# A change to a kernel

A Trainium2 kernel in raw Bass for eight cores. Each change is traced through the code before it is run; then its result is given, and at the end why.

## The inputs

From the reference program:

~~~python
kernel_name = 'mk_sandwich_d1_jaxref_1024_862c37'
def setup_inputs(seed: int = 0):
    np.random.seed(seed)
    _w = jnp.asarray
    def _L0_attn_setup():
        import jax, jax.numpy as jnp
        import numpy as np
        B, T = (4, 4096)
        D_MODEL, N_HEADS = (1024, 16)
        N_SINKS, WINDOW = (4, 512)
        D_HEAD = D_MODEL // N_HEADS
        key = jax.random.key(seed)
        k1, k2, k3, k4, k5 = jax.random.split(key, 5)
        s = D_MODEL ** (-0.5)
        x = jax.random.normal(k1, (B, T, D_MODEL), dtype=jnp.float32)
        Wq = jax.random.normal(k2, (D_MODEL, D_MODEL), dtype=jnp.float32) * s
        Wk = jax.random.normal(k3, (D_MODEL, D_MODEL), dtype=jnp.float32) * s
        Wv = jax.random.normal(k4, (D_MODEL, D_MODEL), dtype=jnp.float32) * s
        Wo = jax.random.normal(k5, (D_MODEL, D_MODEL), dtype=jnp.float32) * s
        return {'x': x, 'Wq': Wq, 'Wk': Wk, 'Wv': Wv, 'Wo': Wo}
    _L0_attn_in = _L0_attn_setup()
    def _L0_ffn_setup():
        import jax, jax.numpy as jnp
        import numpy as np
        def _bitlinear(x, w_latent):
            scale = jax.lax.stop_gradient(jnp.clip(jnp.mean(jnp.abs(w_latent), axis=1, keepdims=True), 1e-05, None))
            tern = jnp.clip(jnp.round(w_latent / scale), -1.0, 1.0)
            w = w_latent + jax.lax.stop_gradient(tern - w_latent)
            return x @ (w * scale).T
        key = jax.random.key(seed)
        ks = jax.random.split(key, 6)
        dim, hidden, rank = (1024, 4096, 16)
        B, S = (4, 4096)
        x = jax.random.normal(ks[0], (B, S, dim), dtype=jnp.float32)
        w_fc = 0.02 * jax.random.normal(ks[1], (hidden, dim), dtype=jnp.float32)
        w_proj = 0.02 * jax.random.normal(ks[2], (dim, hidden), dtype=jnp.float32)
        u = 0.02 * jax.random.normal(ks[3], (hidden, rank), dtype=jnp.float32)
        v = 0.02 * jax.random.normal(ks[4], (rank, dim), dtype=jnp.float32)
        fast_b = jax.random.normal(ks[5], (rank, rank), dtype=jnp.float32)
        gate = jnp.float32(0.05)
        return {'x': x, 'fast_b': fast_b, 'w_fc': w_fc, 'w_proj': w_proj, 'u': u, 'v': v, 'gate': gate}
    _L0_ffn_in = _L0_ffn_setup()
    _d = {
        "L0_attn_x": _L0_attn_in["x"],
        "L0_attn_Wq": _L0_attn_in["Wq"],
        "L0_attn_Wk": _L0_attn_in["Wk"],
        "L0_attn_Wv": _L0_attn_in["Wv"],
        "L0_attn_Wo": _L0_attn_in["Wo"],
        "L0_ffn_fast_b": _L0_ffn_in["fast_b"],
        "L0_ffn_w_fc": _L0_ffn_in["w_fc"],
        "L0_ffn_w_proj": _L0_ffn_in["w_proj"],
        "L0_ffn_u": _L0_ffn_in["u"],
        "L0_ffn_v": _L0_ffn_in["v"],
        "L0_ffn_gate": _L0_ffn_in["gate"],
    }
    _x0 = _d["L0_attn_x"]
    _d["L0_attn_x"] = jax.random.normal(jax.random.fold_in(jax.random.key(seed), 1), (2, 16384, 1024), dtype=_x0.dtype)
    del _x0
    return _d
~~~

## The kernel

This version passes the check below. Parts that the changes do not touch are left out, as marked.

~~~python
import numpy as np
from contextlib import ExitStack
import concourse.bass as bass
import concourse.mybir as mybir
from concourse.bass_utils import run_bass_kernel_spmd
F32 = mybir.dt.float32
BF16 = mybir.dt.bfloat16
FP8 = mybir.dt.float8e4
AF = mybir.ActivationFunctionType
ALU = mybir.AluOpType
AX = mybir.AxisListType
B, T, D = 2, 16384, 1024
HF, R = 4096, 16
NH, DH, SINKS, WIN, CTX = 16, 64, 4, 512, 516
# ... lines 15 to 19 left out
TOK = NIN + NACT
EPS = 1e-5
NEG = -1.0e9
TT = 512
NTILE = TOK // TT
NSUB = TT // 128
NI = TOK // 128
ROWB = TOK - 256
DCN = D // 128
HCN = HF // 128
# ... lines 30 to 48 left out
for c in range(24):
    CHUNKS[37 + 11 * c // 16 if c < 16 else 17 + 2 * c if c < 20 else 36 + c
           ].append(c)
# ... lines 52 to 59 left out
T_LAST = T_QUAD + 4 * QSTEPS
T_WO = T_LAST + 3
T_NORM = T_WO + 4
STEP_S = {3: 0, 6: 1, 8: 2, 10: 3}
# ... lines 64 to 72 stand in the diff
          (ALU.subtract, (0, 1), (1, 1)),
          (None, (1, 1), None),
          (ALU.add, (1, 0), (1, 1)),
# ... lines 76 to 85 stand in the diff
    return 2 * product(j, p) + pr + 1
def build_nc():
    nc = bass.Bass("TRN2", target_bir_lowering=False,
                   dynamic_dma_scratch_size=8192)
# ... lines 90 to 107 left out
    t_bc = nc.dram_tensor("bc", [NPROD * 128, HF * 2], FP8, kind="Internal")
    t_out = nc.dram_tensor("out", [TOK, D], F32, kind="ExternalOutput")
    with ExitStack() as octx:
        sbuf = lambda n, s, dt: octx.enter_context(nc.sbuf_tensor(n, s, dt))
        s_fc = sbuf("Sfc", [128, DCN * HF], BF16)
        s_pj = sbuf("Spj", [128, HCN * D], FP8)
        hsc2 = sbuf("hsc2", [128, NFU], F32)
        oscb = sbuf("oscb", [128, D], F32)
        cvec = sbuf("cvecs", [128, 8], F32)
        identb = sbuf("identb", [128, 128], BF16)
        identf = sbuf("identf", [128, 128], F32)
        r2 = sbuf("r2", [128, HCN * TT], BF16)
        xnT = sbuf("xnT", [128, DCN * TT], BF16)
        xs = [sbuf(f"xs{i}", [128, D], F32) for i in range(2)]
        xn = [sbuf(f"xn{i}", [128, D], BF16) for i in range(2)]
        rpp = [sbuf(f"rpp{i}", [128, TT], F32) for i in range(2)]
        c21 = [sbuf(f"c21{i}", [128, 512], F32) for i in range(2)]
        st6 = sbuf("st6", [128, 12], F32)
        s2 = sbuf("s2", [128, 24], F32)
        mv1 = sbuf("mv1", [128, 2 * NI], F32)
        mv2 = sbuf("mv2", [128, 2 * NI], F32)
        lv1 = sbuf("lv1", [128, NI], F32)
        lv2 = sbuf("lv2", [128, NI], F32)
# ... lines 131 to 136 stand in the diff
        rthr = sbuf("rthr", [128, NFU], F32)
        xy = [sbuf(f"xy{i}", [128, D], F32) for i in range(4)]
        with ExitStack() as rctx:
            r2b = rctx.enter_context(
                nc.sbuf_tensor("r2b", [128, HCN * TT], BF16))
        with ExitStack() as pctx:
# ... lines 143 to 151 left out
            stg = xy + [psb(f"stg{i}", [128, D], F32) for i in range(3)] + xs
# ... lines 153 to 155 left out
        with ExitStack() as actx:
# ... lines 157 to 175 left out
            with ExitStack() as lctx:
                lsb = lambda n, s, dt: lctx.enter_context(
                    nc.sbuf_tensor(n, s, dt))
                lrow = lsb("lrow", [128, D], F32)
                lnb = lsb("lnb", [128, D], BF16)
            with ExitStack() as kctx:
                ksb = lambda n, s, dt: kctx.enter_context(
                    nc.sbuf_tensor(n, s, dt))
# ... lines 184 to 212 left out
        yy = xy[2:4]
# ... lines 214 to 241 left out
        def xn_of(i):
            return xne[i - 6] if i in (6, 7) else xn[i % 2][:]
# ... lines 244 to 247 left out
        sem = lambda n: octx.enter_context(nc.semaphore(n))
# ... lines 249 to 257 left out
        d_xs = [sem("d_xs0"), sem("d_xs1")]
        d_xt = [sem("d_xt0"), sem("d_xt1")]
# ... lines 260 to 310 left out
        p_fc = sem("p_fc")
# ... lines 312 to 315 left out
        v_x1 = sem("v_x1")
        a_x1 = sem("a_x1")
        v_xn = sem("v_xn")
        p_xt = sem("p_xt")
# ... lines 320 to 323 left out
        v_y2 = sem("v_y2")
        a_y2 = sem("a_y2")
# ... lines 326 to 330 left out
        d_st = [sem(f"d_st{i}") for i in range(NSTAGE)]
        d_ring = [sem(f"d_ring{i}") for i in range(NRING)]
# ... lines 333 to 340 left out
        a_m4 = sem("a_m4")
        v_t11 = sem("v_t11")
        v_t22 = sem("v_t22")
        v_c12 = sem("v_c12")
# ... lines 345 to 350 stand in the diff
        @block.sync
        def _(sync):
            def turned(m):
                if m in BY_PE:
# ... lines 355 to 373 left out
            def load(dst, i, landed):
                if i >= NI - 2:
                    sync.wait_ge(d_xaw, 32)
                if i == NI - 1:
                    sync.dma_start(dst[:], t_xa[0:128, :]).then_inc(landed,
                                                                    16)
                    return
                sync.dma_start(dst[:], t_x[i * 128:(i + 1) * 128, :]
                               ).then_inc(landed, 16)
                if i == NI - 2:
                    sync.wait_ge(landed, 16 * (i // 2 - 2 if landed is d_xs[0]
                                               else i // 2 + 1))
                    sync.dma_start(dst[0:1, :], t_xa[128:129, :]
                                   ).then_inc(landed, 16)
            def turn(i):
                s = i % NSUB
# ... lines 390 to 404 stand in the diff
                               ).then_inc(d_out[i % 2], 16)
                if i + 2 < NI:
                    load(xr[i % 2], i + 2, d_xr[i % 2])
            def combined(j, p):
                m = product(j, p)
                if m >= NPROD * (NTILE - 2):
                    return
                if m < NPROD:
                    sync.wait_ge(d_st[STAGED[m][0]], 16 * STAGED[m][1])
                if m >= NRING:
                    sync.wait_ge(p_pr, 2 * (m - NRING) + 2)
                p = m % NPROD
                sync.dma_start(s_pj[:, (m % NRING) * 2 * HF:
                                    (m % NRING + 1) * 2 * HF],
                               t_bc[p * 128:(p + 1) * 128, :]
                               ).then_inc(d_ring[m % NRING], 16)
            def attend(t):
                q, s = divmod(t - T_QUAD, QSTEPS)
                if 0 <= q < 4 and s in STEP_D:
                    h = 4 * q + STEP_D[s]
                    sync.wait_ge(v_pn, h + 1)
                    if h > 0:
                        sync.wait_ge(p_o, h)
                    else:
                        sync.wait_ge(v_pad, 1)
                    sync.dma_start_transpose(
                        PT[:].rearrange("p (c t) -> p c t", t=128), Pb[:]
                    ).then_inc(d_pt, 16)
            load(xs[0], 0, d_xs[0])
            wload(0)
            load(xs[1], 1, d_xs[1])
# ... lines 436 to 444 left out
            sync.wait_ge(v_xn, 1)
            wload(7)
            sync.wait_ge(v_xn, 2)
            wload(8)
            for m in range(NUNIT):
# ... lines 450 to 457 left out
                if m == USERS[7][-1]:
                    load(xs[0], 8, d_xs[0])
                if m == USERS[8][-1]:
                    load(xs[1], 9, d_xs[1])
                if m == USERS[1][-1]:
                    load(xr[1], 1, d_xr[1])
                if m == USERS[0][-1]:
# ... lines 465 to 484 stand in the diff
                    sync.wait_ge(p_pj, 4 * NSUB)
                    sync.wait_ge(v_bc, 5)
                    sync.wait_ge(a_bc, 2)
                    for p in range(NRING):
                        combined(2, p)
                else:
# ... lines 491 to 506 stand in the diff
                sync.wait_ge(v_out, NI + half)
                sync.dma_start(t_out[TOK - 128:TOK, cols], yy[1][:, cols]
                               ).then_inc(d_out[1], 16)
            sync.wait_ge(d_out[0], 16 * (NI // 2))
            sync.wait_ge(d_out[1], 16 * (NI // 2) + 16)
        @block.gpsimd
        def _(gp):
# ... lines 514 to 522 left out
            def combined(p):
                k = STAGED[p][0]
                src = (xnT[:] if k == 0 else r2[:, (k - 1) * HF:k * HF])
                gp.dma_start(t_bc[p * 128:(p + 1) * 128, :],
                             src.bitcast(FP8)).then_inc(d_st[k], 16)
            own = [0]
            def settled(inst):
                own[0] += 1
                inst.then_inc(g_own, 1)
                gp.wait_ge(g_own, own[0])
            def group(g):
                gp.wait_ge(a_abs, GRP * g + GRP)
                c = slice(GRP * g, GRP * g + GRP)
                if g < NFU // GRP:
                    settled(gp.tensor_scalar(thr[:, c], wsum[:, c], 0.5 / D,
                                             0.5e-5, ALU.mult, ALU.max))
                    gp.tensor_tensor(hsc2[:, c], thr[:, c], thr[:, c],
                                     ALU.mult)
                    gp.tensor_scalar(nthr[:, c], thr[:, c], -1.0, None,
                                     ALU.mult).then_inc(g_thr, 1)
                    settled(gp.tensor_tensor(rthr[:, c], thr[:, c],
# ... lines 544 to 547 left out
                    gp.tensor_tensor(
# ... lines 549 to 552 left out
                        ALU.mult).then_inc(g_us, 1)
                else:
# ... lines 555 to 565 left out
                    gp.tensor_scalar(nthr[:, q:q + 1], thr[:, q:q + 1], -1.0,
                                     None, ALU.mult).then_inc(g_thr, 1)
# ... lines 568 to 617 left out
        def _(te):
            def turn(i):
                te.wait_ge(v_xn, i + 1)
                if 0 < i < NSUB:
                    te.wait_ge(a_xt, i)
                if i == NSUB:
                    te.wait_ge(v_lr, NFU)
                if i == 2:
                    te.wait_ge(a_ut, 1)
                for dc in range(DCN):
                    tr = te.transpose(turn_bank(i)[:, dc * 128:dc * 128 + 128],
                                      xn_of(i)[:, dc * 128:dc * 128 + 128],
                                      identb[:])
                tr.then_inc(p_xt, 1)
# ... lines 632 to 636 left out
            def rows_in(j):
# ... lines 638 to 641 left out
                te.wait_ge(d_xt[0], 32 * (j - 1))
                te.wait_ge(d_xt[1], 32 * (j - 1))
            def fc(j, hc):
# ... lines 645 to 670 left out
                mm.then_inc(p_fc, 1)
# ... lines 672 to 699 left out
            def prod(j, p, pr):
                m = product(j, p)
                lhs = (xsl, qa, xsl, qb, qd, xsl, qc)[p]
                if pr == 0:
                    te.wait_ge(d_ring[m % NRING], 16 * (m // NRING + 1))
# ... lines 705 to 925 left out
            def attend(t):
                if 1 <= t <= NG:
                    ln_turn(t - 1)
                elif T_QUAD <= t < T_LAST:
                    q, s = divmod(t - T_QUAD, QSTEPS)
                    if s < 2:
                        keys(q, s)
                    elif s == 2:
                        queries(q)
                    elif s in (4, 5):
                        values(q, s - 4)
                    elif s in STEP_S:
                        scores(4 * q + STEP_S[s])
                    elif s in STEP_O:
                        weighted(4 * q + STEP_O[s])
                elif t == T_LAST:
                    row_scores()
                elif t == T_LAST + 1:
                    row_turn()
                elif t == T_LAST + 2:
                    row_weighted()
                elif T_WO <= t < T_WO + 4:
                    outputs(t - T_WO)
# ... lines 949 to 996 left out
            for j in range(NTILE):
                i = NSUB * j
                if j > 1:
                    rows_in(j)
                    for hc in range(HCN):
                        fc(j, hc)
                        if hc % 4 == 3:
                            attend(fc_step(j, hc))
                    for g in range(2 * NPROD):
                        prod(j, *divmod(g, 2))
                        if g in STEP_AFTER:
                            attend(proj_step(j, STEP_AFTER[g]))
# ... lines 1009 to 1013 left out
        def _(sc):
            own = [0]
            def settled(inst):
                own[0] += 1
                inst.then_inc(a_own, 1)
                sc.wait_ge(a_own, own[0])
            def rstd(dst, tmp, var):
                n = var.shape[0]
                settled(sc.activation(tmp, var, AF.Ln, bias=eps_p[0:n, :]))
                return sc.activation(dst, tmp, AF.Exp, scale=-0.5)
            def rstd1(i):
                sc.wait_ge(v_x1, i + 1)
                rstd(rs1[:, i:i + 1], lv1[:, i:i + 1],
                     mv1[:, 2 * i + 1:2 * i + 2]).then_inc(a_x1, 1)
            def rstd2(i):
# ... lines 1029 to 1034 stand in the diff
                sc.activation(xnT3[:, :, s * 128:s * 128 + 128],
                              turn_bank(i).rearrange("p (c t) -> p c t",
                                                     t=128),
                              AF.Copy).then_inc(a_xt, 1)
            def relu(j, hc):
# ... lines 1040 to 1052 left out
                sc.wait_ge(p_fc, n + 1)
                bank = late[hc % 3] if j == 1 else fcb[n % 3][:, 0:TT]
                scale = thr if j == 0 or (j == 1 and hc % 2 == 0) else hsc2
                sc.activation(rpp[n % 2][:], bank, AF.Relu,
                              scale=scale[:, hc:hc + 1]).then_inc(a_rl, 1)
# ... lines 1058 to 1077 left out
            def combine(p, blk):
                _, (e, h), _ = COMBOS[p]
                k, turns = STAGED[p]
                if turns == 2:
                    sc.wait_ge(d_st[k], 16)
                if k > 0:
                    sc.wait_ge(p_pj, 2 * NSUB)
                cs = slice(4 * blk, 4 * blk + 4)
                cp = sc.activation(stage[k][:, cs, :],
                                   spj_even[:, cs, e,
                                            h * 512:h * 512 + 512], AF.Copy,
                                   saturate=False)
                if blk == 3:
                    cp.then_inc(a_bc, 1)
            def first_part(j, pr):
# ... lines 1093 to 1096 left out
                sc.wait_ge(p_pr, groups_to(j, SUM_AD, pr))
# ... lines 1098 to 1100 left out
            def copy_12(j, pr):
                sc.wait_ge(p_pr, groups_to(j, ONLY_A, pr))
                sc.activation(yy[pr][:, high], pbank[2 * ONLY_A + pr],
                              AF.Copy).then_inc(a_m3, 1)
            def copy_21(j, pr):
                if j > 2:
                    sc.wait_ge(v_y21, 2 * (j - 3) + pr + 1)
                sc.wait_ge(p_pr, groups_to(j, ONLY_D, pr))
                sc.activation(c21[pr][:], pbank[2 * ONLY_D + pr],
                              AF.Copy).then_inc(a_m4, 1)
            def evac(n):
                sc.wait_ge(p_un, EVAC[n])
                sc.activation(sfc3[:, :, n * 128:n * 128 + 128],
                              pt[:].rearrange("p (c t) -> p c t", t=128),
                              AF.Copy).then_inc(a_ev, 1)
# ... lines 1116 to 1122 left out
            def out_scale(half):
                sc.wait_ge(p_osc, 4 * half + 4)
                if half == 0:
                    sc.wait_ge(p_xt, 2 * NSUB)
                sc.activation(oscb[:, half * 512:half * 512 + 512],
                              fcb[2][:, 0:512], AF.Copy,
                              scale=8.0).then_inc(a_osc, 1)
            def ut_copy(g):
# ... lines 1131 to 1133 left out
                sc.activation(uTs[0:16, (g % 2) * 512:(g % 2) * 512 + 512],
                              pt[0:16, 0:512], AF.Copy).then_inc(a_ut, 1)
# ... lines 1136 to 1139 left out
            def ln_turned(g):
                n = GROWS[g]
                sc.wait_ge(p_lt, g + 1)
                sc.activation(
                    ctxT3[:, :, g * 128:g * 128 + n],
                    xb[g % 2].rearrange("p (c t) -> p c t", t=128)[:, :, 0:n],
                    AF.Copy).then_inc(a_lt, 1)
# ... lines 1147 to 1176 left out
            def scores(h):
# ... lines 1178 to 1180 left out
                sc.activation(Pb[:, 0:CTX], Sm[:], AF.Exp, scale=0.125,
                              bias=nmx[:, 1:2],
                              accum_out=nmx[:, 2:3]).then_inc(a_e, 1)
            def weighted(h):
                if h % 2 == 1:
                    sc.wait_ge(p_o, h + 1)
                    sc.activation(OT3[:, h // 2, 0:128], xh[1][:, 128:256],
                                  AF.Copy).then_inc(a_o, 1)
            def row_scores():
                sc.wait_ge(v_mx, NH + 1)
                sc.activation(sB[:, 4:8], sB[:, 0:4], AF.Exp, scale=0.125,
                              bias=nmx[0:NH, 1:2],
                              accum_out=nmx[0:NH, 2:3]).then_inc(a_e, 1)
            def row_turn():
                sc.wait_ge(p_bt, 1)
                sc.activation(pBT[:], xb[0][0:SINKS, 0:NH],
                              AF.Copy).then_inc(a_bt, 1)
# ... lines 1198 to 1205 left out
            def outputs(p):
                if p % 2 == 1:
# ... lines 1208 to 1210 left out
                    sc.activation(yB[:, cols], xh[1][0:1, :],
                                  AF.Copy).then_inc(a_wo, 1)
            def attend(t):
# ... lines 1214 to 1249 left out
            settled(sc.activation(lv1[:, 0:1], cvec[:, 0:1], AF.Ln))
            rstd1(0)
            abssum(0)
            sc.wait_ge(d_w, 48)
            sc.activation(fbTg[:], fbTf[:], AF.Copy,
                          scale=gatef[0:16, 0:1]).then_inc(a_fbg, 1)
            rstd1(1)
# ... lines 1257 to 1259 left out
            rstd1(2)
# ... lines 1261 to 1263 left out
            sc.activation(gfold[:], pjp[0:16, :], AF.Copy,
                          scale=0.5).then_inc(a_g, 1)
            ut_copy(0)
            rstd1(3)
# ... lines 1268 to 1273 left out
            for n in range(NUNIT):
# ... lines 1275 to 1281 left out
                if n in STATS:
                    rstd1(STATS[n])
# ... lines 1284 to 1293 left out
                    relu(0, n - 3)
                    square(0, n - 3)
                if n > 1 and n % GRP == 0 and n + 4 < NFU:
                    ut_copy(n // GRP + 1)
# ... lines 1298 to 1348 stand in the diff
            settled(sc.activation(nmean[:, 1:2], nmean[:, 0:1], AF.Copy,
                                  scale=rs2[:, NI - 1:NI]))
            sc.activation(yy[1][:, 512:1024], yy[1][:, 512:1024], AF.Identity,
                          scale=rs2[:, NI - 1:NI],
                          bias=nmean[:, 1:2]).then_inc(a_half, 1)
        @block.vector
        def _(ve):
            own = [0]
            stats_made = [0]
            def settled(inst):
                own[0] += 1
                inst.then_inc(v_own, 1)
                ve.wait_ge(v_own, own[0])
            def rows1(i):
                if i in (2, 3):
                    return x0[i - 2]
                return xe[i - 4] if 4 <= i < 8 else xs[i % 2][:]
            def stats1(i):
                if i in (2, 3):
                    ve.wait_ge(d_x0[i - 2], 16)
                elif 4 <= i < 8:
                    ve.wait_ge(d_xe[i - 4], 16)
                else:
                    ve.wait_ge(d_xs[i % 2], 16 * (1 if i < 2 else i // 2 - 2)
                               + (16 if i == NI - 2 else 0))
                if i > 0:
                    ve.wait_ge(v_x1, i)
                ve.bn_stats(st6[:, 0:6], rows1(i)[:, 0:512])
                settled(ve.bn_stats(st6[:, 6:12], rows1(i)[:, 512:1024]))
                ve.bn_aggr(mv1[:, 2 * i:2 * i + 2], st6[:]).then_inc(v_x1, 1)
            def apply1(i):
# ... lines 1380 to 1395 stand in the diff
                if half == 0 and i > 1:
                    ve.wait_ge(d_out[i % 2], 16 * (i // 2))
                if i < NSUB and half == 0:
                    src = held[i]
                    ve.wait_ge(p_early, i + 1)
                else:
                    src = pjb[i % 2] if i < NSUB else pjb[half]
                    ve.wait_ge(p_pj, n + 1)
                ve.tensor_tensor(yy[i % 2][:, cols], src, oscb[:, cols],
                                 ALU.mult).then_inc(v_y, 1)
                ve.wait_ge(v_y, n + 1)
                stat(i, half)
            def stat(i, half):
                if i > 1:
                    ve.wait_ge(v_y2, i - 1)
                at = 12 * (i % 2) + 6 * half
                stats_made[0] += 1
                ve.bn_stats(s2[:, at:at + 6],
                            yy[i % 2][:, 512 * half:512 * half + 512]
                            ).then_inc(v_st, 1)
            def stats2(i):
                ve.wait_ge(v_st, stats_made[0])
# ... lines 1418 to 1430 stand in the diff
                                 ALU.add).then_inc(v_out, 1)
            def turned(i):
                s = i % NSUB
                ve.wait_ge(p_xt, i + 1)
# ... lines 1435 to 1437 left out
                               ).then_inc(v_xt, 1)
            def last_rows(i):
                ve.wait_ge(v_y2, i + 1)
                ve.tensor_scalar(nmean[:, 0:1], mv2[:, 2 * i:2 * i + 1], -1.0,
                                 None, ALU.mult).then_inc(v_nm, 1)
                ve.wait_ge(d_xr[1], 16 * (i // 2 + 1))
                ve.wait_ge(a_y2, i + 1)
                settled(ve.tensor_scalar(yy[1][:, 0:512], yy[1][:, 0:512],
                                         mv2[:, 2 * i:2 * i + 1],
                                         rs2[:, i:i + 1],
                                         ALU.subtract, ALU.mult))
                for half in range(2):
                    cols = slice(512 * half, 512 * half + 512)
                    if half == 1:
                        ve.wait_ge(a_half, 1)
                    ve.tensor_tensor(yy[1][:, cols], yy[1][:, cols],
                                     xr[1][:, cols], ALU.add
                                     ).then_inc(v_out, 1)
            def square(j, hc):
# ... lines 1457 to 1466 left out
                ve.tensor_tensor(squares(j)[:, hc * TT:(hc + 1) * TT], bank,
                                 rpp[n % 2][:], ALU.mult).then_inc(v_r2, 1)
            def cut(n):
# ... lines 1470 to 1479 left out
                if n < NFU:
                    ve.wait_ge(p_lr, 2 * n + 2)
                    ve.scalar_tensor_tensor(
                        below[n % 2][:], stg[SLOT[n]][:], nthr[:, c:c + 1],
                        (xp, pjp)[n % 2][:], ALU.is_lt,
                        ALU.subtract).then_inc(v_lr, 1)
                    ve.wait_ge(v_lr, n + 1)
                else:
                    settled(ve.tensor_scalar(below[n % 2][:],
# ... lines 1489 to 1493 left out
                ve.scalar_tensor_tensor(dst, stg[SLOT[n]][:],
                                        thr[:, c:c + 1], below[n % 2][:],
                                        ALU.is_gt, ALU.subtract,
                                        saturate=sat).then_inc(v_ab, 1)
            def combine(p, blk):
                op, (e0, h0), (e1, h1) = COMBOS[p]
                k, turns = STAGED[p]
                if p == SUM_AD:
                    ve.wait_ge(p_fc, 2 * HCN)
                else:
                    ve.wait_ge(p_pj, 2 * NSUB)
                if turns == 2:
                    ve.wait_ge(d_st[k], 16)
                cs = slice(4 * blk, 4 * blk + 4)
                made = ve.tensor_tensor(
                    stage[k][:, cs, :],
                    spj_even[:, cs, e0, h0 * 512:h0 * 512 + 512],
                    spj_even[:, cs, e1, h1 * 512:h1 * 512 + 512], op,
                    saturate=False)
                if blk == (2 if p == DIF_CA else 3):
                    made.then_inc(v_bc, 1)
            def sum_ad(j, blk):
# ... lines 1516 to 1519 left out
                ve.wait_ge(v_r2, HCN * (j - 2) + HCN // 2 + 4 * blk + 4)
                ve.tensor_tensor(xsl[:, c, :], qa[:, c, :], qd[:, c, :],
                                 ALU.add).then_inc(v_xs, 1)
            def sum_ab(j, pr):
                t = pair(pr)
                ve.wait_ge(p_pr, groups_to(j, SUM_AD, pr))
                ve.tensor_tensor(xsl[:, :, t], qa[:, :, t], qb[:, :, t],
                                 ALU.add).then_inc(v_xab, 1)
            def dif_bd(j, pr):
                t = pair(pr)
                ve.tensor_tensor(qb[:, :, t], qb[:, :, t], qd[:, :, t],
                                 ALU.subtract).then_inc(v_bd, 1)
            def sum_cd(j, pr):
                t = pair(pr)
                ve.wait_ge(p_pr, groups_to(j, SUM_AB, pr))
                ve.tensor_tensor(xsl[:, :, t], qc[:, :, t], qd[:, :, t],
                                 ALU.add).then_inc(v_xcd, 1)
            def dif_ca(j, pr):
                t = pair(pr)
                ve.tensor_tensor(qc[:, :, t], qc[:, :, t], qa[:, :, t],
                                 ALU.subtract).then_inc(v_ca, 1)
            def add_12(j, pr):
                ve.wait_ge(a_m3, 2 * (j - 2) + pr + 1)
                ve.wait_ge(p_pr, groups_to(j, SUM_AB, pr))
# ... lines 1544 to 1574 left out
            def y12(j, pr):
                ve.wait_ge(v_c12, 2 * (j - 2) + pr + 1)
                settled(ve.tensor_tensor(yy[pr][:, high], yy[pr][:, high],
                                         oscb[:, high], ALU.mult))
                stat(NSUB * j + pr, 1)
# ... lines 1580 to 1584 left out
            def y22(j, pr):
# ... lines 1586 to 1588 left out
                ve.wait_ge(p_pr, groups_to(j, DIF_CA, pr))
# ... lines 1590 to 1596 left out
            def y21(j, pr):
# ... lines 1598 to 1600 left out
                ve.tensor_tensor(yy[pr][:, low], c21[pr][:], oscb[:, low],
                                 ALU.mult).then_inc(v_y21, 1)
# ... lines 1603 to 1616 left out
            def ln_end(g):
# ... lines 1618 to 1621 left out
                ve.tensor_scalar(lnb[0:n, :], crow[g % 2][0:n, :],
                                 amv[0:n, 2 * g:2 * g + 1],
                                 ars[0:n, g:g + 1], ALU.subtract,
                                 ALU.mult).then_inc(v_lnr, 1)
            def scores(h):
# ... lines 1627 to 1633 left out
                ve.tensor_scalar(nmx[:, 1:2], nmx[:, 0:1], 0.125, None,
                                 ALU.mult).then_inc(v_mx, 1)
            def weights_of(h):
# ... lines 1637 to 1641 left out
                ve.tensor_scalar(Pb[:, 0:CTX], Pb[:, 0:CTX], nmx[:, 3:4],
                                 None, ALU.mult).then_inc(v_pn, 1)
            def row_scores():
# ... lines 1645 to 1650 left out
                ve.tensor_scalar(nmx[0:NH, 1:2], nmx[0:NH, 0:1], 0.125, None,
                                 ALU.mult).then_inc(v_mx, 1)
                ve.wait_ge(a_e, NH + 1)
                settled(ve.reciprocal(nmx[0:NH, 3:4], nmx[0:NH, 2:3]))
                ve.tensor_scalar(pB[:], sB[:, 4:8], nmx[0:NH, 3:4], None,
                                 ALU.mult).then_inc(v_pn, 1)
# ... lines 1657 to 1661 left out
            def residual_end(k, y, x):
# ... lines 1663 to 1665 left out
                settled(ve.tensor_scalar(y, y, amv[0:n, 2 * g:2 * g + 1],
                                         ars[0:n, g:g + 1], ALU.subtract,
                                         ALU.mult))
                ve.wait_ge(d_act, 16 * (k + 1))
                ve.tensor_tensor(y, y, x, ALU.add).then_inc(v_att, 1)
            def attend_end(t):
                q, s = divmod(t - T_QUAD, QSTEPS)
                if 0 <= t < NG:
                    ln_end(t)
                elif 0 <= q < 4 and s in STEP_S:
                    weights_of(4 * q + STEP_S[s])
                elif t == T_NORM:
                    residual_end(0, yA, xA)
                elif t == T_NORM + 1:
                    residual_end(1, yB[:], xB)
            def attend(t):
                if 0 <= t < NG:
                    ln(t)
                elif T_QUAD <= t < T_LAST:
                    q, s = divmod(t - T_QUAD, QSTEPS)
                    if s in STEP_S:
                        scores(4 * q + STEP_S[s])
                elif t == T_LAST:
                    row_scores()
                elif t == T_NORM:
                    residual(0, yA)
                elif t == T_NORM + 1:
                    residual(1, yB[:])
            stats1(0)
            stats1(1)
            apply1(0)
            apply1(1)
            stats1(2)
            apply1(2)
            stats1(3)
            cut(0)
            apply1(3)
            cut(1)
            for n in range(NUNIT):
# ... lines 1705 to 1712 left out
                if n + 1 in STATS:
                    stats1(STATS[n + 1])
                if n in STATS:
                    apply1(STATS[n])
            for hc in LATE:
# ... lines 1718 to 1788 stand in the diff
                    elif p == ONLY_A:
                        add_22(j, pr, p)
                        if pr == 1:
                            dif_bd(j, 0)
                            dif_bd(j, 1)
                    elif p == SUM_AB:
                        add_12(j, pr)
                        add_11(j, pr, p)
# ... lines 1797 to 1831 stand in the diff
def _stage_inputs(L0_attn_x, Wq, Wk, Wv, Wo, fast_b, w_fc, w_proj, u, v, gate):
    x = np.ascontiguousarray(np.asarray(L0_attn_x, dtype=np.float32))
    def _stw(W):
# ... lines 1835 to 1856 left out
    for core in range(8):
# ... lines 1858 to 1874 left out
        in_maps.append(m)
# ... lines 1876 to 1894 left out
~~~

## The check

Each version is built for the chip and then run in the instruction-level simulator with its race detector on. The run must end, and the outputs must be finite and agree with the reference within bounds. A version can fail by a data race, a semaphore race, a deadlock, NaN or inf, wrong values, a read of memory that it has not written, or a refusal by the build. The simulator fills memory that was never written with NaN and refuses most reads of bytes that still belong to an earlier tile.

## Change 1, to the kernel above

~~~diff
--- before.py
+++ after.py
@@ -64,9 +64,9 @@
 STEP_D = {4: 0, 7: 1, 9: 2, 11: 3}
 STEP_O = {7: 0, 9: 1, 11: 2, 12: 3}
 def fc_step(j, hc):
-    return 16 * (j - 2) + hc // 4 - 1
+    return 15 * (j - 2) + hc // 4
 def proj_step(j, k):
-    return 16 * (j - 2) + 7 + k
+    return 15 * (j - 2) + 8 + k
 NPROD = 7
 SUM_AD, ONLY_A, SUM_AB, DIF_BD, ONLY_D, SUM_CD, DIF_CA = range(NPROD)
 COMBOS = [(ALU.add, (0, 0), (1, 1)),
@@ -76,10 +76,10 @@
           (ALU.subtract, (1, 0), (0, 0)),
           (None, (0, 0), None),
           (ALU.add, (0, 0), (0, 1))]
-STAGED = [(0, 1), (1, 1), (0, 2), (2, 1), (3, 1), (4, 1), (4, 2)]
+STAGED = [(0, 1), (2, 1), (1, 1), (3, 1), (2, 2), (1, 2), (4, 1)]
 NSTAGE = 5
 NRING = 3
-STEP_AFTER = {1: 0, 3: 1, 4: 2, 6: 3, 8: 4, 10: 5, 11: 6, 13: 7}
+STEP_AFTER = {2 * p + 1: p for p in range(NPROD)}
 def product(j, p):
     return NPROD * (j - 2) + p
 def groups_to(j, p, pr):
@@ -131,6 +131,7 @@
         rs1 = sbuf("rs1", [128, NI], F32)
         rs2 = sbuf("rs2", [128, NI], F32)
         nmean = sbuf("nmean", [128, 2], F32)
+        off = [sbuf(f"off{i}", [128, 2], F32) for i in range(2)]
         wsum = sbuf("wsum", [128, NUNIT], F32)
         thr = sbuf("thr", [128, NFU + OCN], F32)
         nthr = sbuf("nthr", [128, NFU + OCN], F32)
@@ -345,6 +346,8 @@
         v_c22 = sem("v_c22")
         v_c21 = sem("v_c21")
         v_y21 = sem("v_y21")
+        a_xn = sem("a_xn")
+        a_n2 = sem("a_n2")
         v_own = sem("v_own")
         a_own = sem("a_own")
         block = octx.enter_context(nc.Block())
@@ -390,15 +393,8 @@
                 sync.dma_start_transpose(
                     xnT3[:, :, s * 128:s * 128 + 128], xn_of(i)
                 ).then_inc(d_xt[i % 2], 16)
-            def after_norm1(i):
-                if i >= NI:
-                    return
-                sync.wait_ge(v_xn, i + 1)
-                if i % NSUB == 0:
-                    sync.wait_ge(p_fc, HCN * (i // NSUB))
-                turn(i)
-                if i + 2 < NI:
-                    load(xs[i % 2], i + 2, d_xs[i % 2])
+            def normed(i):
+                sync.wait_ge(a_xn, i - 2 * NSUB + 1)
             def after_norm2(i):
                 sync.wait_ge(v_out, i + 1)
                 sync.dma_start(t_out[i * 128:(i + 1) * 128, :], yy[i % 2][:]
@@ -465,20 +461,23 @@
                     load(xr[0], 0, d_xr[0])
             for i in range(NSUB):
                 if i < 2:
-                    sync.wait_ge(v_xn, 2 * NSUB + i + 1)
+                    normed(8 + i)
                     load(xs[i], 10 + i, d_xs[i])
                 after_norm2(i)
             sync.wait_ge(p_fc, 2 * HCN)
-            sync.wait_ge(d_st[0], 32)
+            sync.wait_ge(d_st[0], 16)
             turn(8)
             turn(9)
-            for s in range(NSUB):
-                if s < 3:
-                    after_norm2(NSUB + s)
-                if s < 2:
-                    after_norm1(10 + s)
+            for i in range(NSUB, 2 * NSUB - 1):
+                after_norm2(i)
+                if i < 6:
+                    normed(6 + i)
+                    turn(6 + i)
+                    load(xs[i % 2], 8 + i, d_xs[i % 2])
             for j in range(2, NTILE):
                 i = NSUB * j
+                more = j < NTILE - 1
+                sixth_tile = j == NTILE - 2
                 attend(fc_step(j, 3))
                 if j == 2:
                     after_norm2(i - 1)
@@ -491,16 +490,31 @@
                     after_norm2(i - 2)
                     after_norm2(i - 1)
                 for hc in range(7, HCN, 4):
+                    if more and not sixth_tile and hc in (15, 19):
+                        k = i + 4 + hc // 4 - 3
+                        normed(k)
+                        load(xs[k % 2], k + 2, d_xs[k % 2])
                     attend(fc_step(j, hc))
-                for g in range(2 * NPROD):
-                    if g in (0, 1, 3, 6):
-                        after_norm1(i + 4 + (0, 1, 3, 6).index(g))
-                    if g % 2 == 1:
-                        combined(j, g // 2 + NRING)
-                    if g in STEP_AFTER:
-                        attend(proj_step(j, STEP_AFTER[g]))
-                    if g in (9, 10):
-                        after_norm2(i + g - 9)
+                if more:
+                    normed(i + 5)
+                    sync.wait_ge(p_fc, HCN * (j + 1))
+                    turn(i + 4)
+                    turn(i + 5)
+                for g in range(1, 2 * NPROD, 2):
+                    p = g // 2
+                    combined(j, p + NRING)
+                    if sixth_tile and g == 1:
+                        load(xs[0], NI - 2, d_xs[0])
+                        load(xs[1], NI - 1, d_xs[1])
+                    if more and g == (7 if sixth_tile else 3):
+                        for k in (i + 6, i + 7):
+                            normed(k)
+                            turn(k)
+                            if not sixth_tile:
+                                load(xs[k % 2], k + 2, d_xs[k % 2])
+                    if p in (4, 5):
+                        after_norm2(i + p - 4)
+                    attend(proj_step(j, p))
             after_norm2(NI - 2)
             for half in range(2):
                 cols = slice(512 * half, 512 * half + 512)
@@ -1029,6 +1043,32 @@
                 sc.wait_ge(v_y2, i + 1)
                 rstd(rs2[:, i:i + 1], lv2[:, i:i + 1],
                      mv2[:, 2 * i + 1:2 * i + 2]).then_inc(a_y2, 1)
+            def apply1(i):
+                sc.wait_ge(v_x1, i + 1)
+                sc.activation(off[0][:, 0:1], mv1[:, 2 * i:2 * i + 1],
+                              AF.Copy, scale=-1.0)
+                settled(rstd(rs1[:, i:i + 1], lv1[:, i:i + 1],
+                             mv1[:, 2 * i + 1:2 * i + 2]))
+                settled(sc.activation(off[0][:, 1:2], off[0][:, 0:1],
+                                      AF.Copy, scale=rs1[:, i:i + 1]))
+                if i < 10:
+                    sc.wait_ge(p_xt, i - 3)
+                else:
+                    sc.wait_ge(d_xt[i % 2], 16 * (i // 2 - 4))
+                sc.activation(xn_of(i), xs[i % 2][:], AF.Identity,
+                              scale=rs1[:, i:i + 1], bias=off[0][:, 1:2]
+                              ).then_inc(a_xn, 1)
+            def norm2(i):
+                sc.wait_ge(v_y2, i + 1)
+                sc.activation(off[1][:, 0:1], mv2[:, 2 * i:2 * i + 1],
+                              AF.Copy, scale=-1.0)
+                settled(rstd(rs2[:, i:i + 1], lv2[:, i:i + 1],
+                             mv2[:, 2 * i + 1:2 * i + 2]))
+                settled(sc.activation(off[1][:, 1:2], off[1][:, 0:1],
+                                      AF.Copy, scale=rs2[:, i:i + 1]))
+                sc.activation(yy[i % 2][:], yy[i % 2][:], AF.Identity,
+                              scale=rs2[:, i:i + 1], bias=off[1][:, 1:2]
+                              ).then_inc(a_n2, 1)
             def turned(i):
                 s = i % NSUB
                 sc.wait_ge(p_xt, i + 1)
@@ -1298,51 +1338,49 @@
             out_scale(1)
             for hc in LATE:
                 second(hc)
-            rstd1(8)
-            rstd2(0)
-            rstd1(9)
-            rstd2(1)
-            rstd2(2)
-            combine(SUM_AB, 0)
-            combine(SUM_AB, 1)
-            rstd2(3)
-            combine(SUM_AB, 2)
-            combine(SUM_AB, 3)
-            rstd2(4)
-            combine(SUM_CD, 0)
-            combine(SUM_CD, 1)
-            rstd1(10)
-            rstd2(5)
-            combine(SUM_CD, 2)
-            combine(SUM_CD, 3)
-            rstd1(11)
-            rstd2(6)
+            apply1(8)
+            norm2(0)
+            apply1(9)
+            for i in range(1, NSUB):
+                norm2(i)
+            for blk in range(4):
+                combine(SUM_AB, blk)
+            for i in range(NSUB, 2 * NSUB - 1):
+                norm2(i)
+                if i < 6:
+                    apply1(6 + i)
+                    combine(SUM_CD, 2 * (i - NSUB))
+                    combine(SUM_CD, 2 * (i - NSUB) + 1)
             for j in range(2, NTILE):
                 i = NSUB * j
                 more = j < NTILE - 1
+                sixth_tile = j == NTILE - 2
                 for hc in range(HCN):
                     relu(j, hc)
                     if hc == 3:
-                        rstd2(i - 1)
+                        norm2(i - 1)
                     if hc % 4 == 3:
                         attend(fc_step(j, hc))
-                if more:
-                    rstd1(i + 4)
+                    if more and hc in (10, 13):
+                        apply1(i + 4 + (hc - 10) // 3)
                 for g in range(2 * NPROD):
+                    p = g // 2
                     if g < 2:
                         first_part(j, g)
-                    elif g // 2 == ONLY_A:
+                    elif p == ONLY_A:
                         copy_12(j, g % 2)
-                    elif g // 2 == ONLY_D:
+                    elif p == ONLY_D:
                         copy_21(j, g % 2)
                     if g in STEP_AFTER:
                         attend(proj_step(j, STEP_AFTER[g]))
-                    if more and g in (1, 3, 6):
-                        rstd1(i + 5 + (1, 3, 6).index(g))
-                    if g in (8, 9):
-                        rstd2(i + g - 8)
-                    if g == 12:
-                        rstd2(i + 2)
+                    if more and g == (5 if sixth_tile else 1):
+                        apply1(i + 6)
+                        apply1(i + 7)
+                    if g in (9, 10):
+                        norm2(i + g - 9)
+                    if g == 12 and j < NTILE - 1:
+                        norm2(i + 2)
+            norm2(NI - 2)
             rstd2(NI - 1)
             sc.wait_ge(a_y2, NI)
             sc.wait_ge(v_nm, 1)
@@ -1380,16 +1418,9 @@
                 ve.wait_ge(a_x1, i + 1)
                 if 1 < i < 6:
                     ve.wait_ge(p_xt, i - 1)
-                elif 7 < i < 10:
-                    ve.wait_ge(p_xt, i - 3)
-                elif i > 9:
-                    ve.wait_ge(d_xt[i % 2], 16 * (i // 2 - 4))
                 ve.tensor_scalar(xn_of(i), rows1(i),
                                  mv1[:, 2 * i:2 * i + 1], rs1[:, i:i + 1],
                                  ALU.subtract, ALU.mult).then_inc(v_xn, 1)
-            def norm1(i):
-                stats1(i)
-                apply1(i)
             def scaled(i, half):
                 n = 2 * i + half
                 cols = slice(512 * half, 512 * half + 512)
@@ -1418,13 +1449,8 @@
                 ve.bn_aggr(mv2[:, 2 * i:2 * i + 2],
                            s2[:, 12 * (i % 2):12 * (i % 2) + 12]
                            ).then_inc(v_y2, 1)
-            def norm2(i):
-                ve.wait_ge(a_y2, i + 1)
-                settled(ve.tensor_scalar(yy[i % 2][:], yy[i % 2][:],
-                                         mv2[:, 2 * i:2 * i + 1],
-                                         rs2[:, i:i + 1],
-                                         ALU.subtract, ALU.mult))
             def plus_x(i):
+                ve.wait_ge(a_n2, i + 1)
                 ve.wait_ge(d_xr[i % 2], 16 * (i // 2 + 1)
                            + (16 if i == NI - 2 else 0))
                 ve.tensor_tensor(yy[i % 2][:], yy[i % 2][:], xr[i % 2][:],
@@ -1718,71 +1744,63 @@
                 if hc % 2 == 1:
                     square(1, hc)
             ve.wait_ge(a_osc, 2)
-            for i in range(NSUB):
+            made = [(p, b) for p in (SUM_AD, ONLY_A, DIF_BD, ONLY_D)
+                    for b in range(4)] + [(DIF_CA, 3)]
+            for i in range(2 * NSUB - 1):
                 scaled(i, 0)
                 if i < 2:
-                    norm1(8 + i)
-                scaled(i, 1)
-                stats2(i)
-                if i < 2:
-                    combine(SUM_AD, 2 * i)
-                    combine(SUM_AD, 2 * i + 1)
-                norm2(i)
-                plus_x(i)
-            made = [(p, b) for p in (ONLY_A, DIF_BD, ONLY_D) for b in range(4)]
-            made.append((DIF_CA, 3))
-            for i in range(NSUB, 2 * NSUB):
-                scaled(i, 0)
-                for p, b in made[:2]:
-                    combine(p, b)
-                made = made[2:]
-                if i in (5, 6):
-                    norm1(5 + i)
-                if i < 2 * NSUB - 1:
-                    scaled(i, 1)
-                    stats2(i)
+                    stats1(8 + i)
+                elif i in (4, 5):
+                    stats1(6 + i)
+                if i > 3:
                     for p, b in made[:2]:
                         combine(p, b)
                     made = made[2:]
-                    norm2(i)
-                    plus_x(i)
+                scaled(i, 1)
+                stats2(i)
+                for p, b in made[:1 if i < NSUB else 2]:
+                    combine(p, b)
+                made = made[1 if i < NSUB else 2:]
+                plus_x(i)
+            scaled(2 * NSUB - 1, 0)
+            for p, b in made:
+                combine(p, b)
             for j in range(2, NTILE):
                 i = NSUB * j
                 more = j < NTILE - 1
+                sixth_tile = j == NTILE - 2
                 if j > 2:
                     y22(j - 1, 1)
-                    attend(proj_step(j - 1, 7))
+                    attend(proj_step(j - 1, 6))
                     y21(j - 1, 1)
                 for hc in range(HCN):
                     if j == 2 and hc % 8 == 0:
-                        k, turns = 1 + hc // 8, 2 if hc == 24 else 1
-                        ve.wait_ge(d_st[k], 16 * turns)
+                        k = 1 + hc // 8
+                        ve.wait_ge(d_st[k], 32 if k < 3 else 16)
                     square(j, hc)
                     if hc % 4 == 0 and hc > 0:
                         attend_end(fc_step(j, hc - 1))
                     if hc == 0 and j > 2:
-                        attend_end(proj_step(j - 1, 7))
+                        attend_end(proj_step(j - 1, 6))
                         stats2(i - 1)
                     elif hc == 0:
                         scaled(i - 1, 1)
                         stats2(i - 1)
                     elif hc == 1 and j > 2:
-                        norm2(i - 2)
-                    elif hc == 2 and j > 2:
                         plus_x(i - 2)
-                    elif hc == 4:
-                        norm2(i - 1)
                     elif hc == 5:
                         plus_x(i - 1)
+                    elif more and hc in (9, 11):
+                        stats1(i + 4 + (hc - 9) // 2)
+                    elif more and not sixth_tile and hc in (22, 25):
+                        stats1(i + 6 + (hc - 22) // 3)
                     if j == 2 and hc in (1, 2, 3):
                         combine(DIF_CA, hc - 1)
                     if hc % 4 == 3:
                         sum_ad(j, hc // 4)
                         attend(fc_step(j, hc))
-                if more:
-                    norm1(i + 4)
                 attend_end(fc_step(j, HCN - 1))
-                for g in range(2 * NPROD):
+                for g in range(2 * NPROD - 1):
                     p, pr = divmod(g, 2)
                     if p == SUM_AD:
                         sum_ab(j, pr)
@@ -1797,35 +1815,29 @@
                         sum_cd(j, pr)
                     elif p == DIF_BD:
                         add_11(j, pr, p)
+                        y12(j, pr)
                         dif_ca(j, pr)
-                        y12(j, pr)
                     elif p == ONLY_D:
                         add_11(j, pr, p)
                         y11(j, pr)
                         stats2(i + pr)
-                        if pr == 1:
-                            norm2(i)
-                            plus_x(i)
                     elif p == SUM_CD:
                         add_22(j, pr, p)
                         add_21(j, pr)
-                        if pr == 0:
-                            norm2(i + 1)
-                            plus_x(i + 1)
+                        plus_x(i + pr)
                     elif pr == 0:
                         y22(j, 0)
                         y21(j, 0)
                         stats2(i + 2)
-                    if g in STEP_AFTER and g < 13:
+                    if g % 2 == 0 and g > 0:
+                        attend_end(proj_step(j, p - 1))
+                    if sixth_tile and g in (4, 5):
+                        stats1(i + 2 + g)
+                    if g in STEP_AFTER:
                         attend(proj_step(j, STEP_AFTER[g]))
-                    if more and g in (1, 3, 6):
-                        norm1(i + 5 + (1, 3, 6).index(g))
-                    if g in STEP_AFTER and g < 13:
-                        attend_end(proj_step(j, STEP_AFTER[g]))
             y22(NTILE - 1, 1)
             y21(NTILE - 1, 1)
             stats2(NI - 1)
-            norm2(NI - 2)
             plus_x(NI - 2)
             last_rows(NI - 1)
     return nc
~~~

### Trace

1. The hunks in order.
- `fc_step`/`proj_step`: 16 attention steps per tile become 15, starting at 0.
- `STAGED`: new stage slots and turns. `STEP_AFTER` becomes g = 1, 3, …, 13.
- `off`: two [128, 2] F32 tiles, 16 bytes per partition in all.
- Two new semaphores, `a_xn` and `a_n2`.
- Sync: `after_norm1` goes, `normed` (on `a_xn`) comes; `d_st[0]` wait 32 becomes 16; the loads and turns of `xs`, `xn`, `xnT` move.
- Scalar: new `apply1` (writes `xn`) and `norm2` (rewrites `yy` in place); the schedule calls them in place of most `rstd1`/`rstd2` calls.
- Vector: `norm1` and `norm2` go, `plus_x` waits `a_n2`, and `stats1`, `combine`, `y12`, `attend` move.

2. Stage slots. p = 0..6 now map to (0,1), (2,1), (1,1), (3,1), (2,2), (1,2), (4,1).
- Stage 1 takes `SUM_AB` then `SUM_CD`, both from Scalar. The second is held by `if turns == 2: sc.wait_ge(d_st[k], 16)`.
- Stage 2 takes `ONLY_A` then `ONLY_D`, both from Vector, with the same guard.
- Stage 0 holds only `SUM_AD`, so 16 is the full count before `turn(8)`.
- Tile 2's squares wait `32 if k < 3 else 16`: k=1 is 32, k=2 is 32, k=3 is 16, k=4 is 16. This matches two, two, one and one stores.
The order of gpsimd's stores is in left-out lines.

3. Does the `made` list run out correctly? It holds 4·4+1 = 17 blocks. Rows 0..3 take one each (4), and rows 4, 5 and 6 take four each (12). The last, `(DIF_CA, 3)`, follows `scaled(7, 0)`. Blocks 0..2 of `DIF_CA` come at hc = 1, 2, 3, with `v_bc` raised on blk 2. That agrees with the sync wait of 5.

4. Scalar's `apply1`.
- `off[0][:, 0:1]` is written without its own increment. The settled Ln and the settled Exp follow on the same in-order queue before the Copy that reads it.
- `off[0][:, 1:2]` is settled before it serves as bias, and `rs1` is settled before it serves as scale.
- Operands: `AF.Identity` with a per-partition scale and bias, SBUF in and out. The ScalarE page allows pointer operands for both.
- xn slots: row 8 waits p_xt ≥ 5 (row 4 turned), row 10 waits d_xt[0] ≥ 16 (turn 8), row 12 waits 32. All are right.

5. Who holds the load of `xs` back? `normed(i)` waits `a_xn >= i - 7`: row 8 gives 1, row 13 gives 6. Scalar's calls run in row order 8, 9, 10, …, 31, so the counts are exact. Scalar's own wait `v_x1 >= i + 1` also puts Vector's `stats1` read before the load.
- Middle trip j=3, i=12: hc 15 and 19 give k = 16, 17, with loads 18, 19. Then come turns 16, 17, and at g=3 turns 18, 19 with loads 20, 21.
- j=6, i=24: loads 30, 31 at g=1 after `normed(29)`, turns 30, 31 at g=7.
- `landed` for row 30 is 16·13: loads 0, 8, 10, …, 30 number 13. It closes.

6. Attention steps. Tile j covers 15(j−2) up to 15(j−2)+14. Vector's `attend_end` for a projection step falls at the next even g, and step 6's falls at hc 0 of the next tile. None is lost. In tile 6, `stats1(30)` at g=4 needs the attention rows, so the last attention step has to be at most 69. `T_QUAD` and `QSTEPS` are in left-out lines, so this stays open and is not counted.

7. `norm2` on Scalar and `plus_x` on Vector.
- `norm2(i)` waits `v_y2 >= i + 1`. That follows both `bn_stats` of the row, so Vector's reads of `yy` are over.
- `plus_x(i)` waits `a_n2 >= i + 1`. Calls of `norm2`: 0..6, then per tile i−1 at hc 3, i and i+1 at g 9 and 10, i+2 at g 12, and `norm2(NI - 2)` after the loop. Rows 0..NI−2 each occur once, in order, so `a_n2` ends at NI−1. `plus_x(NI - 2)` needs NI−1. That handshake is sound.

8. What goes with the removed `rstd2` calls? The old `rstd2(i)` ended `.then_inc(a_y2, 1)`. The removed lines plus the surviving one call it for rows 0..6, for i−1, i, i+1, i+2 of each later tile, and for NI−1. That is NI increments. So the visible calls alone made the whole count, and no unseen call is implied.
In the new code, `norm2` does `settled(rstd(rs2[:, i:i + 1], ...))`, where `settled` increments `a_own`, and its last activation increments `a_n2`. Neither touches `a_y2`. The only remaining `rstd2` call is `rstd2(NI - 1)`. `a_y2` therefore ends at 1.

9. Which waits on `a_y2` remain?
- Vector's old `norm2` with `ve.wait_ge(a_y2, i + 1)` is gone.
- Directly after `rstd2(NI - 1)`, Scalar keeps the context line `sc.wait_ge(a_y2, NI)`.
- Vector's `last_rows(NI - 1)`, which the diff does not alter, keeps `ve.wait_ge(a_y2, i + 1)`, that is `a_y2 >= NI`.
NI is `NSUB * NTILE`, with NSUB = 4 and NTILE above 2, so well over 1. Does another increment exist? `a_y2` counts ScalarE's rstd of the second norm; every printed use is in these places. A second source in left-out lines would have made the old waits on exact row counts meaningless.

10. Run to the end. After the last tile Scalar does `norm2(NI - 2)`, then `rstd2(NI - 1)` when Vector's `stats2(NI - 1)` raises `v_y2` to NI. `a_y2` goes from 0 to 1. Scalar then stands at `a_y2 >= NI` for ever, so the final `nmean` copy and `a_half` are never issued. Vector finishes `plus_x(NI - 2)`, raises `v_nm`, and stands at its own `a_y2 >= NI`. Sync stands at `sync.wait_ge(v_out, NI + half)`. Nothing else can release them.

11. Is anything met earlier? In-place `yy` rewriting is ordered both ways (step 7). The moved `y12` before `dif_ca` touches `yy` and `qc`, which are disjoint. The two new `off` tiles hold 16 bytes per partition. A legality refusal is not visible: `AF.Copy` with a per-partition scale and `AF.Identity` with scale and bias APs stand already in the final rows of the kernel.

12. Weighing. The open points (attention step deadline, gpsimd's order) are only possible faults. The stranded `a_y2` count is certain on every schedule: one increment against waits for NI on both ScalarE and VectorE. The forecast is a hang in the last row tile, after the other rows have been produced.

Verdict before the run: it deadlocks (chance of passing: 3 in 100).

### Result

The version deadlocked.

~~~text
DeadlockException: Deadlock detected!
simulate(): machine quiescent with 5 timeline(s) still parked — deadlock:
  Core 0: DVE is stuck at I-10699 (EventSemaphore, just before kernel.py:1471): a_y2 (Sem196) is 1 and must be >= 32. Everything found on this core that adds to it has run; ACT I-8436 (Activation, kernel.py:1037) is the last in program order.
  Core 0: ACT is stuck at I-8437 (EventSemaphore, just before kernel.py:1387): a_y2 (Sem196) is 1 and must be >= 32. Everything found on this core that adds to it has run; ACT I-8436 (Activation, kernel.py:1037) is the last in program order.
  Core 0: PE is stuck at I-10713 (EventSemaphore, just after kernel.py:746): barrier_Pool_Activation_PE_DVE_SP_release (Sem97) is 0 and must be >= 1. PL I-10720 (EventSemaphore) would add 4, but comes 1 instruction after I-10719, where PL is stuck.
  Core 0: SP is stuck at I-565 (EventSemaphore, just before kernel.py:522): v_out (Sem197) is 31 and must be >= 32. DVE I-10702 (TensorTensor, kernel.py:1479) would add 1, but comes 3 instructions after I-10699, where DVE is stuck; 1 more instruction would add to it.
  Core 0: PL is stuck at I-10719 (EventSemaphore, just after kernel.py:630): barrier_Pool_Activation_PE_DVE_SP_gather (Sem96) is 1 and must be >= 4. ACT I-10710 (Drain, just after kernel.py:1389) would add 1, but comes 6 instructions after I-8437, where ACT is stuck; 2 more instructions would add to it.
~~~

## Trying a fix

Steps 8 to 10 found this fault: ACT and DVE stand at `a_y2` 1 against 32, which is `NI`, because only `rstd2(NI - 1)` still adds to it. Both waits need a count of 1; SP's `v_out` 31 and the barrier waits follow from them.

~~~diff
--- before.py
+++ after.py
@@ -1383,5 +1383,5 @@
             norm2(NI - 2)
             rstd2(NI - 1)
-            sc.wait_ge(a_y2, NI)
+            sc.wait_ge(a_y2, 1)
             sc.wait_ge(v_nm, 1)
             settled(sc.activation(nmean[:, 1:2], nmean[:, 0:1], AF.Copy,
@@ -1468,5 +1468,5 @@
                                  None, ALU.mult).then_inc(v_nm, 1)
                 ve.wait_ge(d_xr[1], 16 * (i // 2 + 1))
-                ve.wait_ge(a_y2, i + 1)
+                ve.wait_ge(a_y2, 1)
                 settled(ve.tensor_scalar(yy[1][:, 0:512], yy[1][:, 0:512],
                                          mv2[:, 2 * i:2 * i + 1],
~~~

The single increment comes from the Exp that writes the last column of `rs2`, so a wait for 1 still orders both readers behind it. `last_rows` then raises `v_out` to 32 and 33, which SP awaits, and ScalarE raises `a_half`. No space or other count changes. What remains is a fault that the hang hid, such as a race in the final rows or wrong values in the outputs, which were not yet compared. Chance of passing: 88 in 100.

The patched version passed the check.

The run confirms both edited waits: every timeline finishes, with no race and with outputs within bounds; the patched version was not run on a chip. The patch cures the fault and adds no order beyond what is needed, since each reader still waits for the one activation that writes its column of `rs2`. It gives up no part of the change. No run tested either hunk alone.

## Why change 1 failed

The rule comes from the code: a semaphore wait is met only if enough increments exist. Before the change, `rstd2(i)` ended in `.then_inc(a_y2, 1)` and ran for rows 0..6 (7), four rows in each of tiles 2 to 7 (24), and the last row (1). Those calls supplied the count of 32 that the unchanged waits ask for. A chip would hang too, by the code's arithmetic; the Trainium skill's page on debugging hangs lists unsatisfiable semaphore waits as a cause.

The trace in hindsight. The forecast was right, and by the real cause. Steps 8, 9 and 10 decided it, and they hold. Two side remarks are loose. Step 6's "None is lost" overlooks tile 7: VectorE's loop there ends at g = 12 and no tile follows, so it never calls the last projection step, number 89; that step lies past the deadline of 69, so no work is missed. Step 7 lists the `norm2` call for row i+2 in every tile, but the code skips it in tile 7, which is why the call after the loop does not repeat row 30; its total stands. Step 9 argued, from the old waits on exact row counts, that the left-out lines hold no second source of `a_y2`; the message settles that, as everything found that adds to it had run. The doubts left open in steps 2 and 6, the order of gpsimd's stores and the attention deadline at step 69, are settled for the simulator by the patched version, which leaves both as they were.

To carry over. When a change replaces calls to a helper that increments a semaphore, recount the increments that remain and compare them with every wait on that semaphore, including unchanged waits in a special-cased last iteration on other engines.
